# A change to a kernel

A Trainium2 kernel in Tile. Each change is traced through the code before it is run; then its result is given, and at the end why.

## The inputs

From the reference program:

~~~python
kernel_name = 'mk_decoder_preln_d1_seqx_r4_195fe3'
~~~

The reference program's inputs, by name, type and shape:

~~~text
x: float32 [16, 128, 1024]
ctx_4096: float32 [16, 128, 1024]
L0_attn_Wq: float32 [1024, 1024]
L0_attn_Wk: float32 [1024, 256]
L0_attn_Wv: float32 [1024, 256]
L0_attn_Wo: float32 [1024, 1024]
L0_ffn_W_res: float32 [16, 1024]
L0_ffn_W_pre: float32 [4, 1024]
L0_ffn_W_post: float32 [4, 1024]
L0_ffn_H_res_base: float32 [4, 4]
L0_ffn_H_pre_base: float32 [4]
L0_ffn_H_post_base: float32 [4]
L0_ffn_gate: float32 [1]
L0_ffn_W_branch: float32 [256, 256]
~~~

## The kernel

This version passes the check below. Parts that the changes do not touch are left out, as marked.

~~~python
import heapq
import math
from contextlib import ExitStack
import numpy as np
import concourse.bass as bass
import concourse.tile as tile
from concourse import mybir
from concourse._compat import with_exitstack
FP = mybir.dt.float32
FR = mybir.dt.float32r
BF = mybir.dt.bfloat16
AF = mybir.ActivationFunctionType
ALU = mybir.AluOpType
AX = mybir.AxisListType
PSUM = bass.MemoryType.PSUM
DRAM = bass.MemoryType.DRAM
B, L, D = 16, 128, 1024
NK = D // 128
HD, NH, NKV = 32, 32, 8
TG = 4
W = TG * 128
NQKV = D + 2 * NKV * HD
ENDS = [7, 13, 16]
TOPK = 9
ITERS = 50
REFRESH = 7
TAU = 0.1
LN_EPS = 1e-5
RMS_EPS = 1.1920929e-07
PERIOD = 33
T_S, T_MX, T_M, T_ST, T_PT, T_SUM, T_DIV, T_OUT = 0, 3.29, 13.22, 1.0, 2.56, 54.8, 422239.83, 5.08
# ... lines 32 to 52 stand in the diff
    freqs = (np.arange(L, dtype=np.float32)[:, None] * inv[None]).astype(np.float32)
    m["cos"] = np.repeat(np.cos(freqs).T, 8, 0)
    m["sin"] = np.repeat(np.sin(freqs).T, 8, 0)
    p = np.arange(128)
    m["mask"] = np.where(p[None] > p[:, None], NEG, 0.0)
    m["ident"] = np.eye(128)
    t, f = np.arange(128)[:, None], np.arange(64)[None]
    sign = (-1.0) ** t
    even = 2 * np.pi * ((t * f) % 128) / 128
    odd = 2 * np.pi * ((t * (2 * f + 1)) % 256) / 256
    im = -np.sin(even)
    im[:, :1] = sign
    m["f_k"] = np.concatenate([np.cos(even), im], 1)
    m["f_c"] = m["f_k"].copy()
    m["f_c"][127, 0] += 128
    m["f_w"] = np.concatenate([np.cos(odd), -np.sin(odd)], 1)
    m["f_u"] = m["f_w"].copy()
# ... lines 70 to 80 stand in the diff
    return np.repeat(np.eye(32, dtype=np.float32), 4, 0)
@with_exitstack
def tile_decoder(ctx: ExitStack, tc, x, cx, wqkv, wo, wlog, base, gate, wb, mats, toks, zero, eye4, out):
# ... lines 84 to 90 stand in the diff
    dram = ctx.enter_context(tc.tile_pool(name="dram", bufs=1, space=DRAM))
    ident = cpool.tile([128, 128], FP, name="ident")
# ... lines 93 to 99 stand in the diff
        r = small.tile([128, 1], FP, name="r")
        ACT.activation(r, ve, AF.Ln)
        r0 = small.tile([128, 1], FP, name="r0")
        ACT.activation(r0, r, AF.Exp, scale=-0.5)
        h = small.tile([128, 1], FP, name="h")
        DVE.scalar_tensor_tensor(h, r0, ve, r0, ALU.mult, ALU.mult)
        DVE.tensor_scalar(h, h, -0.5, 1.5, ALU.mult, ALU.add)
        r1 = small.tile([128, 1], FP, name="r1")
        DVE.tensor_mul(r1, r0, h)
        return r1
    def layernorm(o, i):
        st = small.tile([128, 2, 6], FP, name="st")
        for n in range(2):
            DVE.bn_stats(st[:, n, :], i[:, n * 512 : (n + 1) * 512])
        mv = small.tile([128, 2], FP, name="mv")
        DVE.bn_aggr(mv, st)
        r = rsqrt(mv[:, 1:2], LN_EPS)
        DVE.tensor_scalar(o, i, mv[:, 0:1], r, ALU.subtract, ALU.mult)
        return mv[:, 1:2], r
    def layernorm_act(o, i, sums, norm):
        mean = small.tile([128, 1], FP, name="mean")
        DVE.tensor_scalar(mean, sums[:, 0:1], sums[:, 1:2], -1.0 / D, ALU.add, ALU.mult)
        var = small.tile([128, 1], FP, name="var")
        ACT.activation(o, i, AF.Square, bias=mean, accum_out=var)
        DVE.tensor_scalar_mul(var, var, 1.0 / D)
        r = rsqrt(var, LN_EPS)
        if norm:
            DVE.tensor_mul(mean, mean, r)
            ACT.activation(o, i, AF.Identity, bias=mean, scale=r)
        else:
            DVE.tensor_scalar(o, i, mean, r, ALU.add, ALU.mult)
        return var, r
    def over(a, n):
        return a.unsqueeze(2).to_broadcast([128, a.shape[1], n])
    def repeat(a, n):
        return a.unsqueeze(1).to_broadcast([128, n, a.shape[1]])
    context = ExitStack()
    p2 = context.enter_context(tc.tile_pool(name="att2", bufs=2, side="right"))
    ps_f = ctx.enter_context(tc.tile_pool(name="ps_f", bufs=3, space=PSUM))
    with ExitStack() as att:
        xp = att.enter_context(tc.tile_pool(name="xs", bufs=2))
        wp = att.enter_context(tc.tile_pool(name="w", bufs=1))
        ps_mm = att.enter_context(tc.tile_pool(name="ps_mm", bufs=5, space=PSUM))
        am = p2.tile([128, len(FIRST) - 1, 128], FP, name="am", bufs=1)
        A = {k: am[:, i, :] for i, k in enumerate(FIRST[1:])}
        wh = wp.tile([128, NK, NQKV], FR, name="wh")
        wl = wp.tile([128, NK, NQKV], FR, name="wl")
        nc.scalar.dma_start(out=ident, in_=mats[:, 0, :])
        nc.scalar.dma_start(out=am, in_=mats[:, 1 : len(FIRST), :])
        def weights(j, n):
            k, c = slice(n * 4, n * 4 + 4), slice(j * 256, (j + 1) * 256)
            raw = p2.tile([128, 4, 256], FP, name="raw", padded_shape=[128, 4, 256])
            (SP, nc.scalar)[n].dma_start(out=raw, in_=wqkv[j, n])
            ACT.copy(wh[:, k, c], raw)
            (DVE, POOL)[n].tensor_sub(wl[:, k, c], raw, wh[:, k, c].bitcast(FP))
        def transposed(b, xh, xl):
            xt = p2.tile([128, D], FP, name="xt")
            SP.dma_start(out=xt, in_=x[b])
            layernorm(xt, xt)
            at = slice(b % TG * 128, (b % TG + 1) * 128)
            for h in range(2):
                tp = ps_f.tile([128, 4, 128], FP, name="ps")
                for k in range(4):
                    PE.transpose(tp[:, k, :], xt[:, (4 * h + k) * 128 : (4 * h + k + 1) * 128], ident)
                ACT.copy(xh[h][:, :, at], tp)
                DVE.tensor_sub(xl[h][:, :, at], tp, xh[h][:, :, at].bitcast(FP))
# ... lines 166 to 186 stand in the diff
            for u in range(2):
                ps = ps_mm.tile([128, W], FP, name="mm")
                c = slice(col + u * 128, col + (u + 1) * 128)
                for k in range(NK):
                    h, r = xh[k // 4][:, k % 4, :], xl[k // 4][:, k % 4, :]
                    PE.matmul(ps, lhsT=wh[:, k, c], rhs=h, start=k == 0, stop=False)
                    PE.matmul(ps, lhsT=wh[:, k, c], rhs=r, start=False, stop=False)
                    PE.matmul(ps, lhsT=wl[:, k, c], rhs=h, start=False, stop=k == NK - 1)
                xs.append(ps)
            co, si = repeat(A["cos"], TG), repeat(A["sin"], TG)
            for u in range(2):
                a = p2.tile([128, W], FP, name="ra")
                DVE.tensor_mul(four(a), four(xs[0]), (co, si)[u])
                b = p2.tile([128, W], FP, name="rb")
                DVE.tensor_mul(four(b), four(xs[1]), (si, co)[u])
                POOL.tensor_tensor(a, a, b, (ALU.subtract, ALU.add)[u])
                hi = p2.tile([128, W], FR, name="hi")
                ACT.copy(hi, a)
                lo = p2.tile([128, W], FR, name="lo")
                POOL.tensor_sub(lo, a, hi.bitcast(FP))
                for i, o in enumerate((hi, lo)):
                    SP.dma_start(out=d[:, i, u].rearrange("b c t -> c b t"), in_=four(o.bitcast(FP)))
        def values(g, xh, xl):
            for t in range(TG):
                ps = ps_mm.tile([128, 256], FP, name="mm", padded_shape=[128, W])
                at = slice(t * 128, (t + 1) * 128)
                for k in range(NK):
                    h, r = xh[k // 4][:, k % 4, at], xl[k // 4][:, k % 4, at]
                    vh, vl = wh[:, k, D + 256 :], wl[:, k, D + 256 :]
                    PE.matmul(ps, lhsT=h, rhs=vh, start=k == 0, stop=False)
                    PE.matmul(ps, lhsT=r, rhs=vh, start=False, stop=False)
                    PE.matmul(ps, lhsT=h, rhs=vl, start=False, stop=k == NK - 1)
                v = p2.tile([128, 256], FP, name="v", bufs=1)
                ACT.copy(v, ps)
                SP.dma_start(out=vd[g * TG + t], in_=v)
        def tokens(g):
            xh = [xp.tile([128, 4, W], FR, name=f"xh{h}") for h in range(2)]
            xl = [xp.tile([128, 4, W], FR, name=f"xl{h}") for h in range(2)]
            for t in range(TG):
                transposed(g * TG + t, xh, xl)
                yield xh, xl
        done = [0]
        def more_spectra(n):
            for _ in range(n):
                if done[0] < B:
                    spectra(done[0])
                    done[0] += 1
        blocks = iter([(j, n) for j in (4, 5, 0, 1, 2, 3) for n in range(2)])
        def more_weights(n):
# ... lines 236 to 242 stand in the diff
        for g in range(B // TG):
            xh, xl = ahead
            coming = iter(tokens(g + 1) if g + 1 < B // TG else ())
            more_weights(2)
            rotated(xh, xl, D, kd[g])
            more_weights(2)
            values(g, xh, xl)
            for p in range(4):
                more_weights(2)
                rotated(xh, xl, p * 256, qd[g][:, :, p])
                more_spectra(SPEC[g][p])
                ahead = next(coming, None)
    wp = ctx.enter_context(tc.tile_pool(name="wo", bufs=1, reuse_waits=REUSE))
    q1 = ctx.enter_context(tc.tile_pool(name="seq1", bufs=1, reuse_waits=REUSE))
    q2 = ctx.enter_context(tc.tile_pool(name="seq2", bufs=2, reuse_waits=REUSE))
    q3 = ctx.enter_context(tc.tile_pool(name="seq3", bufs=3, reuse_waits=REUSE))
    late = []
    def q_late():
        if not late:
            more_spectra(B)
            context.close()
            late.append(ctx.enter_context(tc.tile_pool(name="late", bufs=1, side="right", reuse_waits=REUSE)))
        return late[0]
    sk = ctx.enter_context(tc.tile_pool(name="sink", bufs=1, reuse_waits=REUSE))
    ps_sc = ctx.enter_context(tc.tile_pool(name="ps_sc", bufs=2, space=PSUM, reuse_waits=REUSE))
    ps_av = ctx.enter_context(tc.tile_pool(name="ps_av", bufs=1, space=PSUM, reuse_waits=REUSE))
    ps_o = ctx.enter_context(tc.tile_pool(name="ps_o", bufs=1, space=PSUM, reuse_waits=REUSE))
    bm = wp.tile([128, len(SECOND), 128], FP, name="bm")
    M = {k: bm[:, i, :] for i, k in enumerate(SECOND)}
    base_sb = wp.tile([128, 24], FP, name="base_sb")
    gate_sb = wp.tile([128, 1], FP, name="gate_sb")
    toks_sb = wp.tile([128, 32], FP, name="toks_sb")
    eye_sb = wp.tile([128, 16], FP, name="eye_sb")
    wlog_sb = wp.tile([128, NK, 32], FP, name="wlog_sb")
    wb_sb = wp.tile([128, 2, 256], FP, name="wb_sb")
    woh = wp.tile([128, NK, D], FR, name="woh")
    wol = wp.tile([128, NK, D], FR, name="wol")
    identb = wp.tile([128, 128], BF, name="identb")
    maskb = wp.tile([128, 128], BF, name="maskb")
    ones = wp.tile([128, 32], FP, name="ones")
    KS = [wp.tile([98, NKV * 128], FR, name=f"ks{i}") for i in range(2)]
    SP.dma_start(out=bm, in_=mats[:, len(FIRST) :, :])
    nc.scalar.dma_start(out=base_sb, in_=base.partition_broadcast(128))
    nc.scalar.dma_start(out=gate_sb, in_=gate.partition_broadcast(128))
    nc.scalar.dma_start(out=toks_sb, in_=toks)
    nc.scalar.dma_start(out=eye_sb, in_=eye4.partition_broadcast(128))
    nc.scalar.dma_start(out=wlog_sb, in_=wlog.rearrange("(k p) n -> p k n", p=128))
    nc.scalar.dma_start(out=wb_sb, in_=wb.rearrange("(k p) n -> p k n", p=128))
    DVE.tensor_copy(identb, ident)
    DVE.tensor_copy(maskb, M["mask"])
    POOL.memset(ones, 1.0)
    NINTH = [wp.tile([128, 4, 8], FP, name=f"ninth{i}") for i in range(3)]
# ... lines 295 to 306 stand in the diff
    sg = wp.tile([128, 1], FP, name="sg")
    DVE.tensor_scalar(sg, gate_sb, -1.0, 87.0, ALU.mult, ALU.min)
    ACT.activation(sg, sg, AF.Exp)
    DVE.tensor_scalar_add(sg, sg, 1.0)
    sig = wp.tile([128, 1], FP, name="sig")
    DVE.reciprocal(sig, sg)
    rest = wp.tile([128, 1], FP, name="rest")
    DVE.tensor_scalar(rest, sig, -1.0, 1.0, ALU.mult, ALU.add)
    diag = wp.tile([128, 16], FP, name="diag")
    DVE.tensor_scalar_mul(diag, eye_sb, rest)
    scale = 1.0 / math.sqrt(HD)
    def keys(b):
        g, t = divmod(b, TG)
        ks = KS[b % 2]
        rows = kd[g][t].rearrange("i u (d h) t -> i (u d) (h t)", h=8)
        for r, i in enumerate((0, 1, 0)):
            SP.dma_start(out=ks[32 * r : 32 * r + 32, :].bitcast(FP), in_=rows[i])
        return ks
    def queries(b, f):
        g, t = divmod(b, TG)
        qs = q2.tile([98, 2, 1024], FR, name="qs")
        rows = qd[g][t, :, 2 * f : 2 * f + 2].rearrange("i p u (d h) t -> i (u d) p (h t)", h=8)
        for r, i in enumerate((0, 0, 1)):
            SP.dma_start(out=qs[32 * r : 32 * r + 32].bitcast(FP), in_=rows[i])
        return qs.rearrange("r p c -> r (p c)")
    def maxima(b, ks, qs, f):
        mx = small.tile([128, 16], FP, name="mx")
        for s in range(4):
            g = 4 * f + s
            sc = ps_sc.tile([128, 4, 128], FP, name="sc")
            PE.matmul(sc, lhsT=identb, rhs=repeat(maskb, 4), start=True, stop=False)
            for j in range(4):
                h = 4 * s + j
                PE.matmul(
                    sc[:, j, :],
                    lhsT=qs[0:96, h * 128 : (h + 1) * 128],
                    rhs=ks[0:96, g * 128 : (g + 1) * 128],
                    start=False,
                    stop=j == 3,
                )
            DVE.tensor_reduce(mx[:, 4 * s : 4 * s + 4], sc, AX.X, ALU.max)
            yield T_S
        yield T_MX
        tp = ps_sc.tile([16, 128], FP, name="sc", padded_shape=[128, 512])
        PE.transpose(tp, mx, ident)
        nm = q2.tile([16, 2, 128], FR, name="nm")
# ... lines 353 to 359 stand in the diff
        pts = []
        for s in range(4):
            g = 4 * f + s
            st = ps_sc.tile([128, 512], FP, name="sc")
            PE.matmul(
                st, lhsT=ks[:, g * 128 : (g + 1) * 128], rhs=qs[:, s * 512 : (s + 1) * 512], start=True, stop=True
            )
            pt = q3.tile([128, 4, 128], FP, name="pt", bufs=NB["pt"])
            ACT.activation(pt.rearrange("p j t -> p (j t)"), st, AF.Exp, scale=scale)
            POOL.affine_select(
                pt, pt, pattern=[[0, 4], [1, 128]], compare_op=ALU.is_ge, fill=0.0, base=0, channel_multiplier=-1
            )
            pts.append(pt)
            yield T_ST
        yield T_PT
        sm = ps_av.tile([128, 512], FP, name="sm")
        for s, pt in enumerate(pts):
            PE.matmul(sm[32 * s : 32 * s + 32, :], lhsT=ones, rhs=pt, start=True, stop=True)
        av = ps_av.tile([128, 512], FP, name="av")
        for s, pt in enumerate(pts):
            n = (4 * f + s) * HD
            PE.matmul(av[32 * s : 32 * s + 32, :], lhsT=v[:, n : n + HD], rhs=pt, start=True, stop=True)
# ... lines 382 to 416 stand in the diff
        for k in range(NK):
            h, r = (a[:, (k % 4) * 128 : (k % 4 + 1) * 128] for a in cs[k // 4])
# ... lines 419 to 446 stand in the diff
            DVE.max(top[:, i, :], corr[:, i, :])
            DVE.match_replace(kept[:, i, :], top[:, i, :], corr[:, i, :], -BIG)
        ninth = NINTH[turn[0] % len(NINTH)]
        turn[0] += 1
        DVE.tensor_reduce(ninth[:, :, 0], kept, AX.X, ALU.max)
        neg = small.tile([128, 4], FP, name="neg")
        POOL.tensor_scalar_mul(neg, top[:, :, 0], -1.0)
        ex = small.tile([128, 4, TOPK], FP, name="ex")
        DVE.tensor_sub(ex[:, :, 0:8], top, top[:, :, 0:1].to_broadcast([128, 4, 8]))
        DVE.tensor_sub(ex[:, :, 8], ninth[:, :, 0], top[:, :, 0])
        ACT.activation(ex, ex, AF.Exp)
        rs = small.tile([128, 4], FP, name="rs")
        DVE.tensor_reduce(rs, ex, AX.X, ALU.add)
        DVE.reciprocal(rs, rs)
# ... lines 461 to 493 stand in the diff
        ms = small.tile([128, 1], FP, name="ms")
        DVE.scalar_tensor_tensor(ms, r, var, r, ALU.mult, ALU.mult)
        r = rsqrt(ms, RMS_EPS)
        yield T_Z
        zT = q_late().tile([128, NK, 128], FP, name="zT")
        for h in range(2):
            tp = ps_f.tile([128, 4, 128], FP, name="ps")
            for k in range(4):
                PE.transpose(tp[:, k, :], z[:, (4 * h + k) * 128 : (4 * h + k + 1) * 128], ident)
            ACT.copy(zT[:, 4 * h : 4 * h + 4, :], tp)
        yield T_ZT
        ps = ps_f.tile([128, 128], FP, name="ps", padded_shape=[128, 512])
        for k in range(NK):
            s = slice(32 * (k % 4), 32 * (k % 4) + 32)
            PE.matmul(ps[s, :], lhsT=wlog_sb[:, k, :], rhs=zT[:, k, :], start=k < 4, stop=k >= 4)
        lT = q1.tile([128, 128], FP, name="lT")
        ACT.copy(lT, ps)
        yield T_LT
        ps = ps_f.tile([128, 24], FP, name="ps", padded_shape=[128, 512])
        PE.matmul(ps, lhsT=lT, rhs=M["sel"][:, 0:24], start=True, stop=True)
        DVE.scalar_tensor_tensor(lg, ps, r, base_sb, ALU.mult, ALU.add)
        return z
    def branch(b, xt, z, lg):
        hp = small.tile([128, 2, 4], FP, name="hp")
        l4 = lg[:, 16:24].rearrange("p (k n) -> p k n", k=2)
        mx = small.tile([128, 2], FP, name="mx2")
        DVE.tensor_reduce(mx, l4, AX.X, ALU.max)
        DVE.tensor_sub(hp, l4, mx.unsqueeze(2).to_broadcast([128, 2, 4]))
        ACT.activation(hp, hp, AF.Exp)
        DVE.tensor_reduce(mx, hp, AX.X, ALU.add)
        rx = small.tile([128, 2], FP, name="rx")
        DVE.reciprocal(rx, mx)
        DVE.tensor_mul(hp, hp, rx.unsqueeze(2).to_broadcast([128, 2, 4]))
        xp = q_late().tile([128, 256], FP, name="xp")
        if XPA:
            xs = q_late().tile([128, 2, 256], FP, name="xs")
            ACT.activation(xp, z[:, 0:256], AF.Copy, scale=hp[:, 0, 0:1])
            for n in range(1, 4):
                o = xs[:, n % 2, :]
                ACT.activation(o, z[:, n * 256 : (n + 1) * 256], AF.Copy, scale=hp[:, 0, n : n + 1])
                POOL.tensor_add(xp, xp, o)
        else:
            DVE.tensor_scalar_mul(xp, z[:, 0:256], hp[:, 0, 0:1])
            for n in range(1, 4):
                DVE.scalar_tensor_tensor(xp, z[:, n * 256 : (n + 1) * 256], hp[:, 0, n : n + 1], xp, ALU.mult, ALU.add)
        yield T_XP
        tp = ps_f.tile([128, 2, 128], FP, name="ps", padded_shape=[128, 4, 128])
        for k in range(2):
            PE.transpose(tp[:, k, :], xp[:, k * 128 : (k + 1) * 128], ident)
        xpT = q_late().tile([128, 2, 128], FP, name="xpT")
        ACT.copy(xpT, tp)
        yield T_XPT
# ... lines 546 to 564 stand in the diff
        of_cols = lambda a: a.unsqueeze(2).to_broadcast([128, n, 4, 4])
        uv = sk.tile([128, 2, n, 4], FP, name=f"uv{gi % 2}")
        un, vn = uv[:, 0], uv[:, 1]
        P = sk.tile([128, n, 4, 4], FP, name=f"P{gi % 2}")
        for rows in (True, False):
            m = sk.tile([128, n, 4], FP, name=f"m{gi % 2}")
            m_over = over(m.rearrange("p t i -> p (t i)"), 4)
            l = sk.tile([128, n, 4], FP, name=f"l{gi % 2}")
            if rows:
                DVE.tensor_reduce(m, Z, AX.X, ALU.max)
                DVE.tensor_sub(flat(P), flat(Z), m_over)
            else:
                DVE.tensor_sub(flat(P), flat(Z), over(un.rearrange("p t i -> p (t i)"), 4))
                DVE.tensor_reduce(m, turned(P), AX.X, ALU.max)
                DVE.tensor_sub(P, P, of_cols(m))
            ACT.activation(P, P, AF.Exp)
            DVE.tensor_reduce(l, P if rows else turned(P), AX.X, ALU.add)
            ACT.activation(l, l, AF.Ln)
            DVE.tensor_add(un if rows else vn, m, l)
        assert (ITERS - 1) % REFRESH == 0
        for block in range((ITERS - 1) // REFRESH):
            DVE.tensor_sub(flat(P), flat(Z), over(un.rearrange("p t i -> p (t i)"), 4))
            DVE.tensor_sub(P, P, of_cols(vn))
            ACT.activation(P, P, AF.Exp)
            prod = sk.tile([128, 2, n, 4], FP, name=f"prod{gi % 2}", bufs=2)
            for it in range(REFRESH):
                s = sk.tile([128, 2, n, 4], FP, name=f"s{gi % 2}", bufs=2)
                r = sk.tile([128, 2, n, 4], FP, name=f"r{gi % 2}", bufs=2)
                DVE.tensor_reduce(s[:, 0], P, AX.X, ALU.add)
                DVE.reciprocal(r[:, 0], s[:, 0])
                (POOL if SKPS[gi] & 1 else DVE).tensor_mul(flat(P), flat(P), over(r[:, 0].rearrange("p t i -> p (t i)"), 4))
                DVE.tensor_reduce(s[:, 1], turned(P), AX.X, ALU.add)
                DVE.reciprocal(r[:, 1], s[:, 1])
                (POOL if SKPS[gi] & 2 else DVE).tensor_mul(P, P, of_cols(r[:, 1]))
                if it == 0:
                    POOL.tensor_copy(prod, s)
                else:
                    POOL.tensor_mul(prod, prod, s)
            if block < (ITERS - 1) // REFRESH - 1:
                ACT.activation(prod, prod, AF.Ln)
                DVE.tensor_add(uv, uv, prod)
            yield SKS[gi]
        return P
    def mixed(bs, lg):
        n, gi = len(bs), ENDS.index(bs[-1] + 1)
        Z = sk.tile([128, n, 4, 4], FP, name=f"Z{gi % 2}")
        DVE.tensor_scalar_mul(Z.rearrange("p t i j -> p t (i j)"), lg[:, :, 0:16], 1.0 / TAU)
        H = (yield from sinkhorn(Z, n, gi)).rearrange("p t i j -> p t (i j)")
        DVE.scalar_tensor_tensor(H, H, sig, repeat(diag, n), ALU.mult, ALU.add)
        HT = sk.tile([128, n, 4, 4], FP, name=f"HT{gi % 2}")
        POOL.tensor_copy(HT, H.rearrange("p t (i j) -> p t j i", i=4))
        for t, b in enumerate(bs):
            SP.dma_start(out=hd[b], in_=HT[:, t])
        yield 4
        for t, b in enumerate(bs):
            hs = small.tile([128, 4, 4], FP, name="hs")
# ... lines 621 to 629 stand in the diff
                hs.unsqueeze(2).to_broadcast([128, 4, 32, 4]),
                toks_sb.unsqueeze(1).unsqueeze(3).to_broadcast([128, 4, 32, 4]),
            )
            for h in range(2):
                ps = ps_f.tile([128, 2, 256], FP, name="ps")
                for k in range(2):
                    PE.matmul(
                        ps[:, k, :],
                        lhsT=hm[:, 2 * h + k].rearrange("p t i -> p (t i)"),
                        rhs=z[:, 2 * h + k, :],
# ... lines 640 to 654 stand in the diff
    lgs = {}
    def batch(b):
        if b == 0:
# ... lines 658 to 663 stand in the diff
            yield from maxima(b, ks, QS[f], f)
        v = q2.tile([128, 256], FP, name="v")
        SP.dma_start(out=v, in_=vd[b])
        yield T_M
        cs = []
        for f in range(2):
            cs.append((yield from attended(b, ks, QS[f], v, f)))
        yield T_SUM
        xt = q_late().tile([128, D], FP, name="xt", bufs=NB["xt"])
        SP.dma_start(out=xt, in_=x[b])
        sums = small.tile([128, 2], FP, name="sums", bufs=8)
        for n in range(2):
            projected_out(xt, cs, n, sums)
            yield T_OUT
        qn = q_late().tile([128, D], FP, name="qn", bufs=NB["qn"])
# ... lines 679 to 691 stand in the diff
            lgs[bs[0]] = sk.tile([128, len(bs), 24], FP, name="lg", bufs=2)
        lg = lgs[bs[0]][:, b - bs[0], :]
        z = yield from logits(b, xt, lg, sums)
        yield T_LOG
        yield from branch(b, xt, z, lg)
        if b == bs[-1]:
            yield 0.0
            yield from mixed(bs, lgs[bs[0]])
    def fill():
        while done[0] < B and not late:
            more_spectra(1)
            yield T_SPEC
    flows = [(b * PERIOD, b, batch(b)) for b in range(BATCHES)] + [(T_FILL, B, fill())]
    heapq.heapify(flows)
    while flows:
        t, b, flow = heapq.heappop(flows)
        if (wait := next(flow, None)) is not None:
            heapq.heappush(flows, (t + wait, b, flow))
    if not late:
        more_spectra(B)
        context.close()
_OUT = ((B, L, D), np.float32)
def kernel(**inputs):
    import concourse.bacc as bacc
    from concourse.bass_utils import run_bass_kernel_spmd
    a = {k: np.asarray(v) for k, v in inputs.items()}
    wq = a["L0_attn_Wq"].reshape(D, 4, 8, 2, HD // 2).transpose(0, 1, 3, 4, 2).reshape(D, D)
    wk = a["L0_attn_Wk"].reshape(D, 8, 2, HD // 2).transpose(0, 2, 3, 1).reshape(D, 256)
    wo = a["L0_attn_Wo"].reshape(2, 4, 4, HD, D).transpose(0, 2, 1, 3, 4).reshape(D, D)
    wlog = np.concatenate([a["L0_ffn_W_res"], a["L0_ffn_W_pre"], a["L0_ffn_W_post"], np.zeros((8, D), np.float32)]).T
    base = np.concatenate(
        [a["L0_ffn_H_res_base"].reshape(-1), a["L0_ffn_H_pre_base"], a["L0_ffn_H_post_base"]]
    )
    given = {
        "x": a["x"],
        "cx": a["ctx_4096"],
        "wqkv": np.concatenate([wq, wk, a["L0_attn_Wv"]], 1).reshape(2, 4, 128, 6, 256).transpose(3, 0, 2, 1, 4),
# ... lines 729 to 735 left out
        "zero": np.zeros((B, 2, D), np.float32),
        "eye4": np.eye(4, dtype=np.float32).reshape(16),
# ... lines 738 to 740 left out
    for name, v in given.items():
        v = np.ascontiguousarray(v)
        arrays[f"in_{name}"] = v
        args.append(nc.dram_tensor(f"in_{name}", v.shape, mybir.dt.from_np(v.dtype), kind="ExternalInput").ap())
    shape, dtype = _OUT
    args.append(nc.dram_tensor("out_0", shape, mybir.dt.from_np(np.dtype(dtype)), kind="ExternalOutput").ap())
# ... lines 747 to 750 left out
~~~

## The check

Each version is built for the chip and then run in the instruction-level simulator with its race detector on. The run must end, and the outputs must be finite and agree with the reference within bounds. A version can fail by a data race, a semaphore race, a deadlock, NaN or inf, wrong values, a read of memory that it has not written, or a refusal by the build. The simulator fills memory that was never written with NaN and refuses most reads of bytes that still belong to an earlier tile. Tile gives a tile its slot at its first write; tiles of one tag take their slots in the order in which the code first writes them, while other ready work may be reordered; a deadlock over slots is found when the kernel is built.

## Change 1, to the kernel above

~~~diff
--- before.py
+++ after.py
@@ -32,21 +32,19 @@
 T_LN, T_X, T_DEL, T_TOP, T_WT, T_X2, T_DLD = 7.24, 5, 0, 9.35, 3.53, 2.3, 1.0
 T_Z, T_ZT, T_LT, T_LOG, T_XP, T_XPT = 15, 2.82, 0.76, 8.03, 14.22, 1.18
 SKS, MIXS = [45.0, 257.52, 400.81, 8, 8, 8], [11.22, 56.61, 24.78, 4, 4, 4]
-NB = dict(mz=2, mx=1, hm=1, z=1, pt=4, xt=3, sv=2, s=2, P=2, qn=1, kept=2, corr=2, wT=2, ch=2, c=3, R=2)
+NB = dict(mz=2, hm=1, z=1, pt=4, xt=3, se=2, so=1, s=1, P=1, qn=1, kept=2, corr=2, wT=2, ch=2, R=2)
 HEAD = [[], [0], [1], [1, 0]]
 SPEC = [[0, 0, 0, 0], [1, 1, 1, 1], [1, 1, 1, 1], [1, 1, 1, 1]]
 BATCHES = 16
 NF, SQ = 2, 0
-XPA, YA = 0, 2
-NEWT = 1
-ACC, RSA = 1, 0
+XPA = 0
 T_FILL, T_SPEC = 39.7, 24.48
 REUSE, LNA = 'tile', 11
 SKPS = [3, 0, 0, 0, 0, 0]
 BIG = 3.0e38
 NEG = -1.0e30
 FIRST = ["ident", "cos", "sin", "f_c", "f_u"]
-SECOND = ["mask", "f_k", "f_w", "g", "ge", "go", "sel"]
+SECOND = ["mask", "f_k", "f_w", "g_re", "g_im", "ge_re", "ge_im", "go_re", "go_im", "sel"]
 def constant_matrices():
     m = {}
     inv = (1.0 / np.float32(500000.0) ** (np.arange(0, HD, 2, dtype=np.float32) / np.float32(HD))).astype(np.float32)
@@ -70,11 +68,12 @@
     m["f_u"][127] -= m["f_w"].sum(0)
     g = np.concatenate([np.cos(even), -np.sin(even)], 1).T * 2 / 128
     g[0], g[64] = 0, sign[:, 0] / 128
-    m["g"] = g
+    twice = lambda k, a: m.update({k + "_re": np.concatenate([a[:64]] * 2), k + "_im": np.concatenate([a[64:]] * 2)})
+    twice("g", g)
     ge = np.concatenate([np.cos(even), np.sin(even)], 1).T / 128
     ge[0], ge[64] = 1 / 256, sign[:, 0] / 256
-    m["ge"] = ge
-    m["go"] = np.concatenate([np.cos(odd), np.sin(odd)], 1).T / 128
+    twice("ge", ge)
+    twice("go", np.concatenate([np.cos(odd), np.sin(odd)], 1).T / 128)
     m["sel"] = (p[:, None] % 32 == p[None]) * 1.0
     return np.ascontiguousarray(np.stack([m[k] for k in FIRST + SECOND], 1).astype(np.float32))
 def constant_tokens():
@@ -84,7 +83,6 @@
     nc = tc.nc
     ACT, DVE, POOL, PE, SP = nc.scalar, nc.vector, nc.gpsimd, nc.tensor, nc.sync
     ACT.preload_act_table_set("natural_log_exp_and_others")
-    MAXQ = ACT
     SPQ = (SP, ACT)[SQ]
     cpool = ctx.enter_context(tc.tile_pool(name="const", bufs=1))
     small = ctx.enter_context(tc.tile_pool(name="small", bufs=3))
@@ -93,7 +91,7 @@
     qd = [dram.tile([TG, 2, 4, 2, 128, 128], FP, name=f"qd{g}") for g in range(B // TG)]
     kd = [dram.tile([TG, 2, 2, 128, 128], FP, name=f"kd{g}") for g in range(B // TG)]
     vd = [dram.tile([128, 256], FP, name=f"vd{b}") for b in range(B)]
-    sd = dram.tile([B, 2, 2, 128, D], FP, name="sd")
+    sd = dram.tile([B, 128, 5, 512], FP, name="sd")
     def rsqrt(v, eps):
         ve = small.tile([128, 1], FP, name="ve")
         DVE.tensor_scalar_add(ve, v, eps)
@@ -166,21 +164,23 @@
         def spectra(b):
             cb = p2.tile([128, D], FP, name="raw")
             SP.dma_start(out=cb, in_=cx[b])
+            halves = lambda a: a.rearrange("p (h c) -> p h c", h=2)
             for i, m in enumerate(("f_c", "f_u")):
-                re, im = sd[b, i, 0], sd[b, i, 1]
                 F = p2.tile([128, D], FP, name="F", bufs=NF)
                 for n in range(2):
                     cols = slice(n * 512, (n + 1) * 512)
                     ps = ps_f.tile([128, 512], FP, name="ps")
                     PE.matmul(ps, lhsT=A[m], rhs=cb[:, cols], start=True, stop=True)
                     ACT.copy(F[:, cols], ps)
-                SPQ.dma_start(out=re[0:64, :], in_=F[0:64, :])
-                o = 1 - i
-                if o:
-                    SPQ.dma_start(out=re[64:65, :], in_=F[64:65, :])
-                SPQ.dma_start(out=re[64 + o : 128, :], in_=F[o:64, :])
-                for h in range(2):
-                    SPQ.dma_start(out=im[64 * h + o : 64 * h + 64, :], in_=F[64 + o : 128, :])
+                to = lambda k: sd[b, :, k].rearrange("(h f) c -> f h c", h=2)
+                if i:
+                    SPQ.dma_start(out=to(3), in_=halves(F[0:64, :]))
+                    SPQ.dma_start(out=to(4), in_=halves(F[64:128, :]))
+                else:
+                    SPQ.dma_start(out=to(2), in_=halves(F[0:64, :]))
+                    SPQ.dma_start(out=to(0)[1:64], in_=halves(F[1:64, :]))
+                    SPQ.dma_start(out=to(0)[0:1], in_=halves(F[64:65, :]))
+                    SPQ.dma_start(out=to(1)[1:64], in_=halves(F[65:128, :]))
         four = lambda a: a.rearrange("p (t l) -> p t l", t=TG)
         def rotated(xh, xl, col, d):
             xs = []
@@ -236,7 +236,7 @@
             for _ in range(n):
                 if (j := next(blocks, None)) is not None:
                     weights(*j)
-        SP.dma_start(out=sd[:, 0, 1, 0:128:64, :], in_=zero)
+        SP.dma_start(out=sd[:, 0:128:64, 1, :], in_=zero[:, :, 0:512])
         for t, ahead in enumerate(tokens(0)):
             for what in HEAD[t]:
                 (more_weights if what else more_spectra)(1)
@@ -295,12 +295,10 @@
     for i in range(3):
         POOL.memset(NINTH[i], -BIG)
     turn = [0]
-    two = wp.tile([128, 1], FP, name="two")
-    POOL.memset(two, 2.0)
     for i in range(2):
         POOL.memset(KS[i][96:98, :].bitcast(FP), 1.0)
     def weights_out(c):
-        raw = q2.tile([128, D], FP, name="sv", bufs=NB["sv"], padded_shape=[128, D])
+        raw = q2.tile([128, D], FP, name="se", bufs=NB["se"], padded_shape=[128, 3 * 512])
         SP.dma_start(out=raw, in_=wo[c * 128 : (c + 1) * 128, :])
         ACT.copy(woh[:, c, :], raw)
         (DVE, POOL)[c % 2].tensor_sub(wol[:, c, :], raw, woh[:, c, :].bitcast(FP))
@@ -353,7 +351,7 @@
         ACT.activation(nm[:, 0], tp, AF.Copy, scale=-1.0)
         DVE.scalar_tensor_tensor(nm[:, 1], tp, -1.0, nm[:, 0].bitcast(FP), ALU.mult, ALU.subtract)
         for i in range(2):
-            MAXQ.dma_start(
+            SP.dma_start(
                 out=qs[96 + i : 97 + i, :].bitcast(FP).rearrange("i (h t) -> i h t", h=16), in_=nm[:, i].bitcast(FP)
             )
     def attended(b, ks, qs, v, f):
@@ -382,35 +380,19 @@
         R = q2.tile([128, 512], FP, name="R", bufs=NB["R"])
         ACT.activation(R, sm, AF.Ln)
         ACT.activation(R, R, AF.Exp, scale=-1.0)
-        c = q2.tile([128, 512], FP, name="c", bufs=NB["c"])
-        if NEWT == 0:
-            DVE.tensor_mul(c, R, av)
-        elif NEWT == 1:
-            DVE.scalar_tensor_tensor(c, R, -1.0, sm, ALU.mult, ALU.mult)
-            DVE.scalar_tensor_tensor(R, c, 2.0, R, ALU.add, ALU.mult)
-            DVE.tensor_mul(c, R, av)
-        elif NEWT == 3:
-            e = q2.tile([128, 512], FP, name="e", bufs=1)
-            DVE.tensor_mul(e, R, sm)
-            DVE.tensor_mul(c, R, av)
-            DVE.scalar_tensor_tensor(c, e, -2.0, c, ALU.add, ALU.mult)
-        else:
-            e = q2.tile([128, 512], FP, name="e", bufs=1)
-            DVE.tensor_mul(e, R, sm)
-            DVE.tensor_mul(c, R, av)
-            if NEWT == 2:
-                ACT.activation(e, e, AF.Identity, bias=two, scale=-1.0)
-            else:
-                POOL.tensor_scalar(e, e, -1.0, 2.0, ALU.mult, ALU.add)
-            POOL.tensor_mul(c, c, e)
+        c = q2.tile([128, 512], FP, name="c", bufs=1)
+        DVE.scalar_tensor_tensor(c, R, -1.0, sm, ALU.mult, ALU.mult)
+        DVE.scalar_tensor_tensor(R, c, 2.0, R, ALU.add, ALU.mult)
+        c = R
+        DVE.tensor_mul(c, R, av)
         ch = q2.tile([128, 512], FR, name="ch", bufs=NB["ch"])
         ACT.copy(ch, c)
         cl = q2.tile([128, 512], FR, name="cl", bufs=NB["ch"])
         POOL.tensor_sub(cl, c, ch.bitcast(FP))
         return ch, cl
-    def added(xt, n, ps, sums, sign=1.0):
+    def added(xt, n, ps, sums):
         o = xt[:, n * 512 : (n + 1) * 512]
-        DVE.scalar_tensor_tensor(o, ps, sign, o, ALU.mult, ALU.add, accum_out=sums[:, n : n + 1])
+        DVE.scalar_tensor_tensor(o, ps, 1.0, o, ALU.mult, ALU.add, accum_out=sums[:, n : n + 1])
     def projected_out(xt, cs, n, sums):
         cols = slice(n * 512, (n + 1) * 512)
         ps = ps_o.tile([128, 512], FP, name="o")
@@ -419,28 +401,56 @@
             PE.matmul(ps, lhsT=h, rhs=woh[:, k, cols], start=k == 0, stop=False)
             PE.matmul(ps, lhsT=r, rhs=woh[:, k, cols], start=False, stop=False)
             PE.matmul(ps, lhsT=h, rhs=wol[:, k, cols], start=False, stop=k == NK - 1)
-        added(xt, n, ps, sums, -1.0 if NEWT == 3 else 1.0)
-    def cross(b, i, of, m, cols):
-        ps = ps_f.tile([128, 512], FP, name="ps")
-        PE.matmul(ps, lhsT=M[m], rhs=of, start=True, stop=True)
-        v = q2.tile([128, 2, 512], FP, name="sv", bufs=NB["sv"], padded_shape=[128, 2, 512])
-        SP.dma_start(out=v, in_=sd[b, i, :, :, cols].rearrange("r p c -> p r c"))
-        s = q_late().tile([128, 512], FP, name="s", bufs=NB["s"])
-        ACT.copy(s[0:64, :], ps[64:128, :])
-        ACT.activation(s[64:128, :], ps[0:64, :], AF.Copy, scale=-1.0)
-        P = q_late().tile([128, 512], FP, name="P", bufs=NB["P"])
-        DVE.tensor_mul(P, v[:, 0, :], ps)
-        POOL.tensor_mul(s, s, v[:, 1, :])
-        POOL.tensor_add(P, P, s)
+        added(xt, n, ps, sums)
+    def spectrum_of_context(b):
+        e = q2.tile([128, 3, 512], FP, name="se", bufs=NB["se"])
+        SP.dma_start(out=e, in_=sd[b, :, 0:3])
+        o = q2.tile([128, 2, 512], FP, name="so", bufs=NB["so"])
+        SP.dma_start(out=o, in_=sd[b, :, 3:5])
+        return e, o
+    def cross(of, m, re_re, re_im, im):
+        ps = [ps_f.tile([128, 512], FP, name="ps") for _ in range(2)]
+        for u in range(2):
+            for h in range(2):
+                PE.matmul(
+                    ps[u][64 * h : 64 * h + 64, :],
+                    lhsT=M[m][:, 64 * u : 64 * u + 64],
+                    rhs=of[h],
+                    start=True,
+                    stop=True,
+                )
+        s = [q_late().tile([128, 512], FP, name=f"s{u}", bufs=NB["s"]) for u in range(2)]
+        P = [q_late().tile([128, 512], FP, name=f"P{u}", bufs=NB["P"]) for u in range(2)]
+        for u in range(2):
+            ACT.copy(s[u], ps[u])
+            DVE.tensor_mul(P[u], (re_re, re_im)[u], ps[u])
+        for u in range(2):
+            POOL.tensor_mul(s[1 - u], s[1 - u], im)
+            POOL.tensor_tensor(P[u], P[u], s[1 - u], (ALU.add, ALU.subtract)[u])
         return P
-    def delays(b, qn, cols):
-        P = cross(b, 0, qn[:, cols], "f_k", cols)
+    def rows_of(h):
+        return slice(64 * h, 64 * h + 64)
+    def correlations(qn, e):
+        P = cross([qn[:, c] for c in cols], "f_k", e[:, 0], e[:, 0], e[:, 1])
         yield T_X
-        cps = ps_f.tile([128, 4, 128], FP, name="ps")
+        cps = [ps_f.tile([128, 4, 128], FP, name="ps") for _ in range(2)]
         for i in range(4):
-            PE.matmul(cps[:, i, :], lhsT=P[:, i * 128 : (i + 1) * 128], rhs=M["g"], start=True, stop=True)
-        corr = q2.tile([128, 4, 128], FP, name="corr", bufs=NB["corr"])
-        ACT.copy(corr, cps)
+            for u, m in enumerate(("g_re", "g_im")):
+                for h in range(2):
+                    PE.matmul(
+                        cps[h][:, i, :],
+                        lhsT=P[u][rows_of(h), i * 128 : (i + 1) * 128],
+                        rhs=M[m][rows_of(h), :],
+                        start=u == 0,
+                        stop=u == 1,
+                    )
+        corrs = []
+        for h in range(2):
+            corr = q2.tile([128, 4, 128], FP, name="corr", bufs=NB["corr"])
+            ACT.copy(corr, cps[h])
+            corrs.append(corr)
+        return corrs
+    def delays(corr):
         top = small.tile([128, 4, 8], FP, name="top")
         kept = q2.tile([128, 4, 128], FP, name="kept", bufs=NB["kept"])
         for i in range(4):
@@ -461,33 +471,41 @@
         for i in range(4):
             DVE.match_replace(kept[:, i, :], ninth[:, i, :], kept[:, i, :], -BIG)
             ACT.activation(corr[:, i, :], corr[:, i, :], AF.Exp, bias=neg[:, i : i + 1])
-            if RSA:
-                ACT.activation(corr[:, i, :], corr[:, i, :], AF.Copy, scale=rs[:, i : i + 1])
-        if not RSA:
-            POOL.tensor_mul(corr, corr, over(rs, 128))
+        POOL.tensor_mul(corr, corr, over(rs, 128))
         DVE.scalar_tensor_tensor(kept, kept, -BIG, corr, ALU.is_equal, ALU.mult)
         return kept
-    def delayed(b, xt, cols, kept, sums):
-        tp = ps_f.tile([128, 4, 128], FP, name="ps")
-        for i in range(4):
-            PE.transpose(tp[:, i, :], kept[:, i, :], ident)
-        wT = q_late().tile([128, 512], FP, name="wT", bufs=NB["wT"])
-        ACT.copy(wT, tp.rearrange("p i l -> p (i l)"))
-        yield T_WT
-        pe = cross(b, 0, wT, "f_k", cols)
+    def delayed(xt, kept, e, odd, sums):
+        wT = []
+        for h in range(2):
+            tp = ps_f.tile([128, 4, 128], FP, name="ps")
+            for i in range(4):
+                PE.transpose(tp[:, i, :], kept[h][:, i, :], ident)
+            wT.append(q_late().tile([128, 512], FP, name="wT", bufs=NB["wT"]))
+            ACT.copy(wT[h], tp.rearrange("p i l -> p (i l)"))
+            yield T_WT
+        pe = cross(wT, "f_k", e[:, 2], e[:, 0], e[:, 1])
         yield T_X2
-        po = cross(b, 1, wT, "f_w", cols)
+        o = [ps_f.tile([128, 512], FP, name="ps") for _ in range(2)]
+        def back(P, k, first):
+            for u, m in enumerate((k + "_re", k + "_im")):
+                for h in range(2):
+                    PE.matmul(
+                        o[h],
+                        lhsT=M[m][rows_of(h), :],
+                        rhs=P[u][rows_of(h), :],
+                        start=first and u == 0,
+                        stop=not first and u == 1,
+                    )
+        po = cross(wT, "f_w", odd[:, 0], odd[:, 0], odd[:, 1])
         yield T_X
-        o = ps_f.tile([128, 512], FP, name="ps")
-        PE.matmul(o, lhsT=M["ge"], rhs=pe, start=True, stop=False)
-        PE.matmul(o, lhsT=M["go"], rhs=po, start=False, stop=True)
-        added(xt, cols.start // 512, o, sums)
-    xd = [dram.tile([128, D], FP, name=f"xd{b}") for b in range(B)]
+        back(pe, "ge", True)
+        back(po, "go", False)
+        for h in range(2):
+            added(xt, h, o[h], sums)
     zd = [dram.tile([128, D], FP, name=f"zd{b}") for b in range(B)]
     hd = [dram.tile([128, 4, 4], FP, name=f"hd{b}") for b in range(B)]
     def logits(b, xt, lg, sums):
-        if YA == 2:
-            SP.dma_start(out=out[b], in_=xt)
+        SP.dma_start(out=out[b], in_=xt)
         z = q_late().tile([128, D], FP, name="z", bufs=NB["z"])
         var, r = layernorm_act(z, xt, sums, LNA & 8) if LNA & 2 else layernorm(z, xt)
         SP.dma_start(out=zd[b], in_=z)
@@ -546,19 +564,11 @@
         ps = ps_f.tile([128, 256], FP, name="ps", padded_shape=[128, 512])
         for k in range(2):
             PE.matmul(ps, lhsT=xpT[:, k, :], rhs=wb_sb[:, k, :], start=k == 0, stop=k == 1)
-        if YA:
-            ys = q_late().tile([128, 4, 256], FP, name="mx", bufs=NB["mx"])
+        if True:
+            ys = z.rearrange("p (i c) -> p i c", i=4)
             for i in range(4):
                 ACT.activation(ys[:, i, :], ps, AF.Copy, scale=hp[:, 1, i : i + 1])
-            if YA == 2:
-                POOL.dma_start(out=out[b], in_=ys.rearrange("p i c -> p (i c)"), accum_op=ALU.add)
-                return
-            POOL.tensor_add(xt, xt, ys.rearrange("p i c -> p (i c)"))
-        else:
-            for i in range(4):
-                o = xt[:, i * 256 : (i + 1) * 256]
-                DVE.scalar_tensor_tensor(o, ps, hp[:, 1, i : i + 1], o, ALU.mult, ALU.add)
-        SP.dma_start(out=out[b] if ACC else xd[b], in_=xt)
+            POOL.dma_start(out=out[b], in_=ys.rearrange("p i c -> p (i c)"), accum_op=ALU.add)
     def sinkhorn(Z, n, gi):
         flat = lambda a: a.rearrange("p t i j -> p (t i) j")
         turned = lambda a: a.rearrange("p t i j -> p t j i")
@@ -621,9 +631,6 @@
             SP.dma_start(out=hs, in_=hd[b].rearrange("(k t) j i -> (t j) k i", k=4))
             z = q_late().tile([128, 4, 256], FP, name="mz", bufs=NB["mz"])
             SP.dma_start(out=z, in_=zd[b].rearrange("(k t) (j c) -> (t j) k c", k=4, j=4))
-            xt = q_late().tile([128, 4, 256], FP, name="mx", bufs=NB["mx"])
-            if not ACC:
-                SP.dma_start(out=xt, in_=xd[b].rearrange("(k t) (j c) -> (t j) k c", k=4, j=4))
             hm = q_late().tile([128, 4, 32, 4], FP, name="hm", bufs=NB["hm"])
             POOL.tensor_mul(
                 hm,
@@ -640,15 +647,9 @@
                         start=True,
                         stop=True,
                     )
-                if ACC:
-                    ACT.copy(xt[:, 2 * h : 2 * h + 2, :], ps)
-                else:
-                    DVE.tensor_add(xt[:, 2 * h : 2 * h + 2, :], xt[:, 2 * h : 2 * h + 2, :], ps)
+                ACT.copy(z[:, 2 * h : 2 * h + 2, :], ps)
             o = out[b].rearrange("(k t) (j c) -> (t j) k c", k=4, j=4)
-            if ACC:
-                POOL.dma_start(out=o, in_=xt, accum_op=ALU.add)
-            else:
-                SP.dma_start(out=o, in_=xt)
+            POOL.dma_start(out=o, in_=z, accum_op=ALU.add)
             yield MIXS[gi]
     groups = [list(range(a, e)) for a, e in zip([0, *ENDS], ENDS)]
     cols = [slice(0, 512), slice(512, 1024)]
@@ -658,6 +659,7 @@
             for c in range(NK):
                 weights_out(c)
         ks = keys(b)
+        e, o = spectrum_of_context(b)
         QS = []
         for f in range(2):
             QS.append(queries(b, f))
@@ -679,13 +681,12 @@
         layernorm_act(qn, xt, sums, LNA & 4) if LNA & 1 else layernorm(qn, xt)
         yield T_LN
         kept = []
-        for c in cols:
-            kept.append((yield from delays(b, qn, c)))
+        for corr in (yield from correlations(qn, e)):
+            kept.append(delays(corr))
             yield T_DEL
         yield T_TOP
         sums = small.tile([128, 2], FP, name="sums", bufs=8)
-        for c, k in zip(cols, kept):
-            yield from delayed(b, xt, c, k, sums)
+        yield from delayed(xt, kept, e, o, sums)
         yield T_DLD
         bs = next(bs for bs in groups if b in bs)
         if b == bs[0]:
~~~

### Trace

1. The diff in order, without judgement.
 - Constants: `NB` gets `se=2, so=1, s=1, P=1`, and loses `mx`, `c`, `sv`. `SECOND` grows from 7 to 10 matrices of 512 bytes.
 - `constant_matrices`: g, ge and go are split into `_re` and `_im`, each half stacked twice.
 - `sd` becomes [B, 128, 5, 512]; `spectra` stores five planes, with column half h on partitions 64h to 64h+63. The zero DMA is re-aimed.
 - `two` goes; `weights_out` borrows tag `se`; the `nm` DMA moves to SP.
 - `attended` computes c in R; `added` loses its sign.
 - `spectrum_of_context`, `cross`, `correlations`, `delays` and `delayed` are rebuilt, touching tag `ps` (pool `ps_f`, 3 banks) and tags s0, s1, P0, P1 in the late pool.
 - `logits`, `branch` and `mixed` always use DMA accumulation into `out`, with z reused in place.
 - `batch` loads e and o early and runs one `correlations` and one `delayed` for both halves.

2. Spectra planes. Rows 0 to 63 of F for `f_c` are real parts, row 64 is the Nyquist row (`im[:, :1] = sign`), and rows 65 to 127 are imaginary. Plane 2 receives F[0:64], plane 0 receives F[64] then F[1:64], and plane 1 rows 1 to 63 receive F[65:128]. Is plane 1 row 0 written? `sd[:, 0:128:64, 1, :]` covers partitions 0 and 64 of that plane, and the source `zero[:, :, 0:512]` has shape [16, 2, 512], which matches. Planes 3 and 4 receive the two halves of the odd spectrum. All five planes are covered.

3. Arithmetic of `cross`. The old product was P = v0·ps + s·v1, with s holding ps imaginary on top and minus ps real below. The new loop gives P0 = re_re·ps0 + im·ps1 and P1 = re_im·ps1 − im·ps0, which is the same. In `correlations`, row 0 of P0 multiplies the DC by the Nyquist plane. Does that spoil the result? `g[0], g[64] = 0, ...` weights that row by zero, and the value is finite, so it does not. In `delayed`, `e[:, 2]` supplies the true DC and `e[:, 0]` the Nyquist value for P1. This agrees with the old planes.

4. Row and column tiles. In `cross`, h writes partitions 64h to 64h+63 of one bank, which are separate quadrants, so each start flag clears only its own half. In `correlations`, K is 64 at partition 64h, and the two row tiles write `cps[0]` and `cps[1]`. The Trainium skill's PSUM page warns that different row tiles must not write one bank together; two live full-bank tiles avoid that. Each group i closes at u=1 before the next start in the same bank, so clearing the written bits loses nothing. In `back`, `o[0]` and `o[1]` are likewise separate.

5. Operands. `DVE.tensor_mul(P[u], (re_re, re_im)[u], ps[u])` has one PSUM input. The POOL operations read s, im and P, all SBUF, so GpSimd never touches PSUM. `ACT.copy(s[u], ps[u])` is an ordinary PSUM read. These are legal.

6. Slots of P0 and P1 in `delayed`. Which tiles are alive together? `pe = cross(wT, "f_k", ...)` first writes P0 and P1, one slot each by `bufs=NB["P"]` with P=1. The readers of pe are the matmuls in `back(pe, "ge", True)`. But the code order is `pe = cross(...)`, then `po = cross(wT, "f_w", ...)`, then `back(pe, ...)`, then `back(po, ...)`. Defining `back` before po emits nothing. So po's first write of P0 must take the one slot while pe's P0 still has its readers ahead. Before the change, P was 2, enough for the one pe and one po of a half.

7. Can `back(pe)` be moved ahead of the blocked multiply? It depends on pe and on slots for `o[0]` and `o[1]`; other ready work may be reordered, so the P tags alone do not settle it. Tag `ps` has three slots. `o` is created by tile() before po, but a slot comes at first write, so the order of first writes within `ps` is: po's ps[0], po's ps[1], o[0], o[1]. Assume the best case, with all three slots free:
 - po's ps[0] takes slot one, by the `f_w` matmuls, u=0.
 - po's ps[1] takes slot two, u=1.
 - o[0] takes slot three at `back(pe)` u=0, h=0.
 - o[1] at u=0, h=1 needs a fourth slot.

8. Who frees a `ps` slot here? po's ps[0] is read by `ACT.copy(s[0], ps[0])` and by `DVE.tensor_mul(P[0], ..., ps[0])`. The multiply needs P0's slot, held by pe until both `back(pe)` matmuls with u=0 have run, h=0 and h=1. The h=1 matmul writes o[1], which has no slot. po's ps[1] waits in the same way through P1, whose release needs the u=1 matmuls into o[0] and o[1]. o[0] is released only after `added(xt, 0, o[0], sums)`, which needs `back(po)`, and that needs po's P tiles. None of the three slots can come free.

9. Is there an escape in s? Tags s0 and s1 of pe are last read by pe's own `POOL.tensor_tensor`, so po's copies proceed, but the second reader of each ps still blocks. Another batch's `ps` tile between them only takes a slot away. The cycle is present for b=0, on every order that keeps first writes within tag `ps`.

10. Remaining places. `weights_out` pads to 3·512, matching `se`. `c = R` in `attended` reads R before overwriting it in order, and the unused c tile was written and read. `so` has one slot, so the next batch's o load waits for this batch's last `f_w` multiply; other loads may go around it. `branch` overwrites z after its reads for xp and after `zd` was stored, which Tile tracks. `mixed` copies into z[:, 2h:2h+2] only after the matmuls of that h.

11. Space. On the left side, `se` and `so` against `sv` add 12288 + 4096 − 8192 = 8192 bytes, c saves 4096, and `bm` adds 1536, for a net 5632 bytes. In the late pool, `mx` saves 4096 while s and P keep their sums. The full total is not formed here, so a refusal for space remains only possible.

12. Weighing. The numerics and layouts close. The certain fault is the pair `P=1` and the order po before `back(pe)`, tied shut by three `ps` banks. The forecast is a cycle over slots, reported when the kernel is built. A space refusal is a weak alternative.

Verdict before the run: it deadlocks (chance of passing: 4 in 100).

### Result

The version deadlocked.

~~~text
DeadlockException: Deadlock detected!
Tile so_3208 (needed by I-3209, InstDMACopy from kernel.py::409) is waiting for a slot of tag 'so' (without tag= or offset=, a tile's tag is its name) of pool 'seq2' (bufs=1); all of that tag's slots are held by so_3037.
Tile xt_4837 (needed by I-4838, InstDMACopy from kernel.py::675) is waiting for a slot of tag 'xt' (without tag= or offset=, a tile's tag is its name) of pool 'late' (bufs=3); all of that tag's slots are held by xt_3521, xt_3873, xt_4342.
Tile ch_3936 (needed by I-3937, InstTensorCopy from kernel.py::389) is waiting for a slot of tag 'ch' (without tag= or offset=, a tile's tag is its name) of pool 'seq2' (bufs=2); all of that tag's slots are held by ch_3577, ch_3662.
Tile se_3669 (needed by I-3670, InstDMACopy from kernel.py::407) is waiting for a slot of tag 'se' (without tag= or offset=, a tile's tag is its name) of pool 'seq2' (bufs=2); all of that tag's slots are held by se_3206, se_3421.
Tile P0_4014 (needed by I-4017, InstTensorTensor from kernel.py::426) is waiting for a slot of tag 'P0' (without tag= or offset=, a tile's tag is its name) of pool 'late' (bufs=1); all of that tag's slots are held by P0_3984.
Tile ps_4005 (needed by I-4104, InstMatmult from kernel.py::492) is waiting for a slot of tag 'ps' (without tag= or offset=, a tile's tag is its name) of pool 'ps_f' (bufs=3); all of that tag's slots are held by ps_4004, ps_4006, ps_4007.
Tile P1_4015 (needed by I-4019, InstTensorTensor from kernel.py::426) is waiting for a slot of tag 'P1' (without tag= or offset=, a tile's tag is its name) of pool 'late' (bufs=1); all of that tag's slots are held by P1_3985.
Tile v_5190 (needed by I-5191, InstDMACopy from kernel.py::668) is waiting for a slot of tag 'v' (without tag= or offset=, a tile's tag is its name) of pool 'seq2' (bufs=2); all of that tag's slots are held by v_4213, v_4695.
[cut]
~~~

## Trying a fix

Steps 6 to 8 found this: P0_4014 and P1_4015 are po's, P0_3984 and P1_3985 pe's. ps_4005 is o[1], shut out by ps_4004 (o[0]) and po's ps_4006, ps_4007. Running back(pe) before po frees both P slots and keeps P=1.

~~~diff
--- before.py
+++ after.py
@@ -497,7 +497,7 @@
                         stop=not first and u == 1,
                     )
+        back(pe, "ge", True)
         po = cross(wT, "f_w", odd[:, 0], odd[:, 0], odd[:, 1])
         yield T_X
-        back(pe, "ge", True)
         back(po, "go", False)
         for h in range(2):
~~~

The first writes become o[0], o[1], po's ps[0], ps[1]. The last two pass through the third bank in turn, since ps[0] needs only s0 and the freed P0. No tile grows. Both o banks stay held over yield T_X, so another flow must manage with one bank; the printed waits suggest it can. Left-out lines and a hidden space or slot fault remain the risk. Chance of passing: 86 in 100.

The patched version passed the check.

The patched version passed, so the printed cycle is gone and no second fault or space refusal lay behind it; it was not run on a chip. The patch cures the fault and keeps `P=1` and the joint halves. It holds both `o` banks over `yield T_X`; a full set of po's products beside a live pe was already given up by `P=1`, not by the patch.

## Why change 1 failed

The rule comes from the check's statement: tiles of one tag take slots in the order of their first writes in code, so the readers that free a slot must not need a tile whose own tag is full and can get a free slot only after those readers, or the tile waiting for their slot, have run. Before the change, `P` was 2, so pe and po of one half had a slot each, and each half had one `o`, first written after both products were made.

On a chip. The build stops while the instructions are being ordered, so no program exists and nothing reaches a chip.

The trace in hindsight. The forecast of the trace was right. Steps 6 to 8 decided it: one P slot, po ahead of `back(pe)`, and four `ps` tiles wanted at once where three slots exist.

Step 11 is false in one small count: "a net 5632 bytes" leaves out the removed `two` tile, which saves 4 bytes, or 32 if padded. Step 1 is also wrong to list `logits` among the accumulating DMAs: its `SP.dma_start(out=out[b], in_=xt)` is a plain store, and only `branch` and `mixed` accumulate. Neither bears on the result.

Step 9's "present for b=0" fits the lowest-numbered `so` tile, so_3037, but the message names no batch. The space doubt of steps 11 and 12 is settled: the patched version enlarges no tile and passed.

To carry over. When a change cuts `bufs` or makes more tiles live together, list each tag's tiles in order of first write and follow the readers which free each slot. Waiting for a full tag is harmless where one of its slots can come free independently; it is a deadlock where the waits lead back to themselves.
